# A change to a kernel

A Trainium2 kernel in raw Bass. Each change is traced through the code before it is run; then its result is given, and at the end why.

## The inputs

From the reference program:

~~~python
kernel_name = 'mk_conv_seq_d1_conv_nchw256_6c61c6'
~~~

The reference program's inputs, by name, type and shape:

~~~text
x: float32 [8, 256, 96, 96]
L0_conv_qkv_w: float32 [768, 256]
L0_conv_qkv_b: float32 [768]
L0_conv_proj_w: float32 [256, 256]
L0_conv_proj_b: float32 [256]
L0_conv_lpe_w: float32 [256, 1, 3, 3]
L0_conv_lpe_b: float32 [256]
L0_conv_lpe_scale: float32 [1]
L0_conv_rpb_table: float32 [529, 8]
L0_conv_ec_w: float32 [1, 1, 3, 3]
L0_conv_bn1_g: float32 [1]
L0_conv_bn1_b: float32 [1]
L0_conv_nl_w: float32 [1, 1]
L0_conv_nl_b: float32 [1]
L0_conv_fr_w: float32 [256, 256, 1, 1]
L0_conv_bn2_g: float32 [256]
L0_conv_bn2_b: float32 [256]
~~~

## The kernel

This version passes the check below. Parts that the changes do not touch are left out, as marked.

~~~python
import math
from contextlib import ExitStack
import numpy as np
import concourse.bass as bass
from concourse import mybir
from concourse.alu_op_type import AluOpType as ALU
ACT = mybir.ActivationFunctionType
AX = mybir.AxisListType
F32 = mybir.dt.float32
U32 = mybir.dt.uint32
C, H, W = 256, 96, 96
HEADS, WS, HD = 8, 12, 32
L = WS * WS
HL = L // 2
CT = C // 128
# ... lines 16 to 18 left out
NS = H // WS
NP = W // (2 * WS)
NT = NP * 4
# ... lines 22 to 27 left out
def shape_constants():
# ... lines 29 to 33 left out
    rowsum = dct.sum(1)
# ... lines 35 to 40 left out
    return {
# ... lines 42 to 45 left out
        "c_eye": f(np.eye(128)),
        "c_zero": f(np.zeros((128, CT * W))),
    }
def build(nc, a, out, B):
# ... lines 50 to 55 stand in the diff
            return ctx.enter_context(nc.sbuf_tensor(name, shape, F32))
        def sem(name):
            return ctx.enter_context(nc.semaphore(name))
        wqkv = sb("wqkv", [128, CT, 3 * C])
        wproj = sb("wproj", [128, CT, C])
        negbias = sb("negbias", [128, CT, LC, L])
        dct = sb("dct", [96, 97])
        meanm = sb("meanm", [96, 96])
        inv = sb("inv", [96, 96])
# ... lines 65 to 71 stand in the diff
        agg = sb("agg", [128, CT, B, 3])
        bn2 = sb("bn2", [128, 2, CT])
        bn2s = sb("bn2s", [128, 6, CT])
        tick = sb("tick", [128, 4])
        AH = sb("AH", [128, C * 96])
        xs = [sb(f"xs{i}", [128, CT, WS + 2, W]) for i in range(2)]
        WORKN = 18056
        work = sb("work", [128, WORKN])
        used = {}
        def carve(phase, *shape):
            n = int(np.prod(shape))
            at = used.get(phase, 0)
            used[phase] = at + n
            assert at + n <= WORKN, (phase, at + n)
            v = work[:, at:at + n]
            names = "abcd"[:len(shape)]
# ... lines 88 to 95 stand in the diff
        sp = [carve("a", LC, L) for _ in range(4)]
# ... lines 97 to 110 stand in the diff
        gs = [carve("f", 4, 96) for _ in range(2)]
        msb = [carve("f", 4) for _ in range(2)]
        xf0 = carve("f", H, 128)[0:96]
        xf1 = AH[0:96, 0:128 * 96].rearrange("p (h c) -> p h c", c=128)
        xf = [xf0, xf1]
        def upper(i):
            at = 128 * 96 + i * CT * 384
            return AH[:, at:at + CT * 384].rearrange("p (t n) -> p t n", t=CT)
# ... lines 119 to 121 left out
        stats = carve("f", CT, NG, 6)
        ag = carve("f", CT, 2)
        xg = [carve("n", 16, 96) for _ in range(8)]
        mm = carve("n", 2, 24)
        mx = carve("n", 4)
        emap = AH[0:96, 96 * 256 - 98 * B:].rearrange("p (b k) -> p b k", b=B)
# ... lines 128 to 133 stand in the diff
        band = carve("n", 3, 96)
        cmap = carve("n", B, 96)
        le = carve("n", B, 96)
        sc = carve("n", 32)
        st6 = carve("n", B, 6)
        accb = carve("n", B)
        ngb = carve("n", B)
        ones = carve("n", 96)
        ones96 = carve("n", 96)
        NB1 = AH[0:96, 0:128 * 96].rearrange("p (k c) -> p k c", c=128)
        NF = AH[:, 128 * 96:128 * 96 + 96 * 96].rearrange("p (k l) -> p k l", l=96)
        ps = ctx.enter_context(nc.psum_tensor("ps", [128, 8, 512], F32))
        psS = [ps[:, c % HG, L * (c // HG):L * (c // HG) + L] for c in range(LC)]
        psT = ps[:, 4, :].rearrange("p (h q) -> p h q", h=HG)
        psRow = 3
        psTL = ps[:, 5, 0:128]
        psTR = ps[:, 5, 128:128 + L]
        psO = ps[:, 6, 0:L]
        psM = 7
        S = {n: sem(n) for n in (
# ... lines 154 to 162 stand in the diff
        n_x = [sem(f"n_x{i}") for i in range(8)]
        f_in = [sem(f"f_in{i}") for i in range(8)]
        f_gelu = [sem(f"f_gelu{i}") for i in range(8)]
        f_out = [sem(f"f_out{i}") for i in range(8)]
        fb = [AH[:, 2304 * i:2304 * (i + 1)] for i in range(8)]
        NCONST, NTAPS, NBIAS = 13, 6, 2 * HG
        def bc(v, n):
            return v.rearrange("(a n) -> a n", a=1).broadcast_to([n, v.shape[0]])
        def wait_apart(eng, *waits):
            values = [v if isinstance(v, int) else eng.snap(v) for _, v in waits]
            for value in values:
                eng.compute_val(value)
            eng.wait_ge(S["consts_in"], 16 * NCONST)
            for (which, _), value in zip(waits, values):
                eng.wait_ge(which, value)
        NPC = 6
# ... lines 179 to 195 stand in the diff
                strip(i * 2 + 1, 1)
                strip(i * 2 + 2, 0)
            strip(NS - 1, 1, last=True)
        block = ctx.enter_context(nc.Block())
        @block.sync
        def _(sy):
            for dst, src in (
                (wqkv[:], a["wqkvT"].rearrange("(t p) n -> p t n", p=128)),
                (wproj[:], a["wprojT"].rearrange("(t p) n -> p t n", p=128)),
# ... lines 205 to 211 stand in the diff
                (bn2[:, 1, :], a["bn2_b"]),
# ... lines 213 to 218 stand in the diff
            def load_units(b, first):
                for ct in range(CT):
                    u = b * CT + ct
                    for g in range(8):
                        if not first or ct:
                            sy.wait_ge(S["n_st1"], u * 32 + 4 * (g + 1) - 32)
                        sy.dma_start(xg[g][0:96],
                                     x[bass.ds(b, 1), ct * 128 + 16 * g:ct * 128 + 16 * g + 16]
                                     .rearrange("b c h w -> h (b c) w")).then_inc(n_x[g], 16)
            load_units(0, True)
            if B > 1:
                with sy.Fori(1, B) as b:
                    load_units(b, False)
            def load_strip(b, s, par, where):
                xi = x[bass.ds(b, 1)].rearrange("b (t p) h w -> p (b t) h w", p=128)
                rows = [(0, s * WS - 1, 1), (1, s * WS, WS), (WS + 1, s * WS + WS, 1)]
                for at, r0, n in rows:
                    if (where == "top" and at == 0) or (where == "bottom" and at == WS + 1):
                        src = a["c_zero"].rearrange("p (t h w) -> p t h w", t=CT, h=1)
                        n = 1
                    else:
                        src = xi[:, :, bass.ds(r0, n), :]
# ... lines 241 to 258 stand in the diff
                    load_strip(b + 1, 0, 0, "top")
                    load_strip(b + 1, 1, 1, "inner")
                xi = x[bass.ds(b, 1)].rearrange("b (t p) h w -> p (b t) (h w)", p=128)
                yi = yscr[bass.ds(b, 1)].rearrange("b (t p) n -> p (b t) n", p=128)
                def load_x(g, par):
                    sy.dma_start(xc[par], xi[:, :, bass.ds(g * 384, 384)]).then_inc(S[f"xc_in{par}"], 16)
                def store_y(g, par):
                    wait_apart(sy, (S["y_ready"], b * NG + g + 1))
                    sy.dma_start(yi[:, :, bass.ds(g * 384, 384)], ys[par]).then_inc(S[f"y_out{par}"], 16)
                wait_apart(sy, (S["f1"], b * NCH + NCH))
                load_x(0, 0)
                load_x(1, 1)
                with sy.Fori(0, NG // 2 - 1) as i:
                    for par in range(2):
                        wait_apart(sy, (S["z_ready"], b * NG + i * 2 + par + 1))
# ... lines 274 to 277 left out
                wait_apart(sy, *[(S[f"y_out{par}"], b * (NG * 8) + NG * 8) for par in range(2)],
# ... lines 279 to 283 left out
            def load_f(b, first):
                yi = yscr[bass.ds(b, 1)].rearrange("b (t p) n -> p (b t) n", p=128)
                for k in range(8):
                    if not first:
                        sy.wait_ge(f_out[k], b * 16)
                    sy.dma_start(fb[k], yi[:, k // 4, 2304 * (k % 4):2304 * (k % 4 + 1)]).then_inc(f_in[k], 16)
# ... lines 290 to 294 left out
        def _(g):
# ... lines 296 to 299 left out
            g.memset(tick[:, 3:4], 0.0).then_inc(S["setup_pool"], 1)
# ... lines 301 to 319 left out
            g.wait_ge(S["bias_rows"], 16 * L)
            for j in range(HG):
                g.dma_start(negbias[:, :, j, :], bscr[0:128, j:j + HG + 1:HG, :]).then_inc(S["bias_in"], 16)
                g.dma_start(negbias[32 * j:32 * j + L - 128, :, HG, :],
                            bscr[128:L, j:j + HG + 1:HG, :]).then_inc(S["bias_in"], 16)
# ... lines 325 to 327 left out
            g.wait_ge(S["m_done"], 1)
            with g.Fori(0, B) as b:
                def strip(s, par, head=False, last=False, first=False):
                    n = b * NS + s
                    def windows(p):
                        src = xs[par if p < NP else 1 - par]
                        if p == NP:
                            wait_apart(g, (S[f"xs_in{1 - par}"], (n + par) * 24 + 48))
                        if p >= 2:
                            wait_apart(g, (S["piece"], (n * NP + p - 2) * NPC + 6))
# ... lines 338 to 342 left out
                        last.then_inc(S["xw_ready"], 1)
                    def normalise(t):
                        g.wait_ge(S["rden_ready"], n * NT + t + 1)
                        g.tensor_tensor(rest[t % 4][:, :, 0:L - 128], sp[t % 4][:, :, 0:L - 128],
                                        rden[t % 4].unsqueeze(2).broadcast_to([128, LC, L - 128]),
                                        ALU.mult).then_inc(S["norm_done"], 1)
                        g.tensor_tensor(sp[t % 4][:, :, L - 128:L], sp[t % 4][:, :, L - 128:L],
                                        rden[t % 4].unsqueeze(2).broadcast_to([128, LC, 128]),
                                        ALU.mult).then_inc(S["norm_done"], 1)
                    if first:
# ... lines 353 to 355 left out
                        for i in range(2):
                            g.memset(q_sb[i][:, :, 2 * L:QN], 0.0).then_inc(S["q_pad"], 1)
# ... lines 358 to 369 left out
                g.wait_ge(S["norm_done"], (b * (NS * NT) + NS * NT) * 2)
                g.tensor_tensor(tick[:, 0:1], tick[:, 3:4], tick[:, 3:4], ALU.add).then_inc(S["image_done"], 1)
                wait_apart(g, (S["image_done"], b * 4 + 4))
# ... lines 373 to 389 left out
        def _(act):
            act.wait_ge(S["consts_in"], 16 * NCONST)
            def b1_half(u):
                for q in range(32):
                    act.wait_ge(S["n_st1"], u * 32 + q + 1)
                    act.activation(NB1[:, :, 4 * q:4 * q + 4],
                                   ps[0:96, q % 3, 0:384].rearrange("p (c k) -> p k c", k=96),
                                   ACT.Copy).then_inc(S["n_b1"], 1)
# ... lines 398 to 406 left out
            freq_half(0, first=True)
# ... lines 408 to 411 left out
            for b in range(B):
                act.activation(cmap[0:96, b, :], ps[0:96, b // 4, 96 * (b % 4):96 * (b % 4) + 96],
                               ACT.Copy).then_inc(S["m_cmap"], 1)
# ... lines 415 to 419 left out
                               scale=sc[0:96, 13:14], accum_out=accb[0:96, b:b + 1]).then_inc(S["m_le"], 1)
            act.wait_ge(S["m_pool"], 1)
            act.activation(ngb[0:96], ps[0:96, 4, 0:B], ACT.Sigmoid, bias=sc[0:96, 3:4],
# ... lines 423 to 429 stand in the diff
                    def piece_out(i):
                        p, k = i // NPC, i % NPC
                        act.wait_ge(S["piece"], n * (NP * NPC) + i + 1)
# ... lines 433 to 436 left out
                        if k in (0, 2):
                            o = act.activation(q_sb[p % 2][:, hg, 0:2 * L], ps[:, psM, 0:2 * L], ACT.Identity,
                                               bias=nqb[:, hg:hg + 1], scale=-SCALE)
                        elif k in (1, 3):
                            o = act.activation(k_sb[p % 2][:, hg, :], ps[:, psM, 0:2 * L], ACT.Identity,
                                               bias=qb[:, 2 + hg:3 + hg])
                        else:
                            if p >= 2:
                                act.wait_ge(S["av"], n * NT + 4 * (p - 1))
                            o = act.activation(v_sb[p % 2][:, k - 4], ps[:, psM, 0:C + CT * HD], ACT.Copy)
# ... lines 447 to 453 left out
                    def pt_out(t):
                        act.wait_ge(S["ptrans"], n * NT + t + 1)
                        if t >= 2:
                            act.wait_ge(S["av"], n * NT + t - 1)
                        act.activation(pt[t % 2][:, 0:HG, 0:128], psT, ACT.Copy).then_inc(S["pt_a"], 1)
                    def o_out(t):
                        at, side = (t, par) if t >= 0 else (t + NT, 1 - par)
                        p, v, hg = at // 4, at // 2 % 2, at % 2
                        w0 = 2 * WS * p + WS * v
                        act.wait_ge(S["av"], n * NT + t + 1)
# ... lines 464 to 469 stand in the diff
                        exps(0)
                        for i in range(4, 6):
                            piece_out(i)
                        exps(1)
                        piece_out(6)
                        return
# ... lines 476 to 481 stand in the diff
                        for i in made[:1]:
                            piece_out(i)
                        pt_out(t)
                        for i in made[1:]:
                            piece_out(i)
# ... lines 487 to 492 stand in the diff
                act.activation(tick[:, 1:2], tick[:, 3:4], ACT.Copy).then_inc(S["image_done"], 1)
                act.wait_ge(S["image_done"], b * 4 + 4)
                def b1_out(q, par):
                    act.wait_ge(S["f1"], b * NCH + q + 1)
                    act.activation(b1[par][0:96], ps[0:96, par, 0:388].rearrange("p (c l) -> p c l", l=97),
                                   ACT.Copy).then_inc(S["b1_ready"], 1)
# ... lines 499 to 501 left out
                def h_out(q):
                    act.wait_ge(S["i1"], b * NCH + q + 1)
                    c0 = 4 * q % 128
                    act.activation(xf[4 * q // 128][:, :, c0:c0 + 4],
                                   ps[0:96, 4 + q % 2, 0:384].rearrange("p (c h) -> p h c", h=96),
                                   ACT.Copy).then_inc(S["h_ready"], 1)
# ... lines 508 to 517 left out
                def y_out(g_, par, free):
# ... lines 519 to 521 left out
                    act.activation(ys[par], ps[:, 4 + 2 * par:6 + 2 * par, 0:384], ACT.Copy).then_inc(S["y_ready"], 1)
# ... lines 523 to 537 left out
                                   bias=bn2s[:, 5, k // 4:k // 4 + 1]).then_inc(f_gelu[k], 1)
        @block.vector
        def _(v):
# ... lines 541 to 547 stand in the diff
                    base = u * 8
                    for kk in range(24):
                        v.wait_ge(S["n_f"], u * 24 + kk + 1)
# ... lines 551 to 557 left out
                    v.tensor_scalar(mx[:, 2:3], mx[:, 0:1], 1e-6, None, ALU.add).then_inc(S["n_chain"], 1)
# ... lines 559 to 561 left out
                    v.tensor_copy(rrep, mx[:, 2:3].broadcast_to([128, 32])).then_inc(S["n_r"], 1)
# ... lines 563 to 572 left out
                    else:
                        v.wait_ge(S["n_chain"], base - 1)
                        v.tensor_tensor(eb, eb, emt, ALU.add).then_inc(S["n_chain"], 1)
# ... lines 576 to 584 left out
            v.tensor_scalar(esum[:], esum[:], 1.0 / C, None, ALU.mult).then_inc(S["n_ec"], 1)
# ... lines 586 to 594 left out
            v.tensor_scalar(sc[0:96, 16:17], sc[0:96, 2:3], 1.0 / W, None, ALU.mult).then_inc(S["m_band"], 1)
# ... lines 596 to 605 left out
            v.tensor_tensor(sc[0:96, 10:11], sc[0:96, 9:10], sc[0:96, 6:7], ALU.add).then_inc(S["m_var_in"], 1)
# ... lines 607 to 613 left out
            v.wait_ge(S["m_ng"], 1)
            link(v.tensor_scalar(ngb[0:96], ngb[0:96], sc[0:96, 4:5], None, ALU.mult))
            v.wait_ge(S["m_sig"], 1)
            v.tensor_tensor(mask[:], le[0:96], ngb[0:96].unsqueeze(2).broadcast_to([96, B, 96]),
                            ALU.mult).then_inc(S["m_done"], 1)
            v.wait_ge(S["bias_in"], 16 * NBIAS)
            v.tensor_scalar(negbias[:], negbias[:], -1.0, None, ALU.mult).then_inc(S["setup_vec"], 1)
            v.wait_ge(S["setup_vec"], 2)
            v.wait_ge(S["m_done"], 1)
            with v.Fori(0, B) as b:
                def strip(s, par, head=False, last=False, first=False):
                    n = b * NS + s
                    def scores_out(t):
                        waits = [(S["scores"], n * NT + t + 1)]
                        if t >= 4:
                            waits.append((S["ptrans"], n * NT + t - 3))
                        wait_apart(v, *waits)
                        for c in range(LC):
                            v.tensor_tensor_reduce(
                                out=sp[t % 4][:, c, :], in0=psS[c],
                                in1=negbias[:, t % 2, c, :], scale=1.0, scalar=BIG, op0=ALU.add, op1=ALU.min,
# ... lines 635 to 638 left out
                    def pt_out(t):
                        v.wait_ge(S["prest"], n * NT + t + 1)
                        if not head or t >= 2:
                            v.wait_ge(S["av"], n * NT + t - 1)
                        v.tensor_copy(pt[t % 2][:, 0:HG, 128:L], psTL.rearrange("p (h q) -> p h q", h=HG)
# ... lines 644 to 683 stand in the diff
                        recip(0)
# ... lines 685 to 716 stand in the diff
                v.wait_ge(S["image_done"], b * 4 + 4)
                def centre(q, par):
                    v.wait_ge(S["f2"], b * NCH + q + 1)
# ... lines 720 to 723 left out
                def gated(q, par):
                    v.wait_ge(S["gate_ready"], b * NCH + q + 1)
                    v.tensor_tensor(gs[par][0:96], ps[0:96, 2 + par, 0:384].rearrange("p (c l) -> p c l", l=96),
                                    tg[par][0:96], ALU.mult).then_inc(S["g_ready"], 1)
# ... lines 728 to 736 left out
                def z_out(g_, par):
                    v.wait_ge(S[f"xc_in{par}"], b * (NG * 8) + (g_ - par) * 8 + 16)
                    v.wait_ge(S["zps"], b * NG + g_ + 1)
                    v.tensor_tensor(zs[par], ps[:, 2 * par:2 * par + 2, 0:384], xc[par], ALU.add).then_inc(S["z_ready"], 1)
# ... lines 741 to 755 left out
                for ct in range(CT):
                    v.bn_aggr(ag[:, ct, :], stats[:, ct].rearrange("p g s -> p (g s)")).then_inc(S["agg_step"], 1)
                v.wait_ge(S["agg_step"], base + 2)
                for ct in range(CT):
                    dst = agg[:, ct, bass.ds(b, 1), :].rearrange("p b s -> p (b s)")
                    v.tensor_copy(dst[:, 1:2], ag[:, ct, 0:1]).then_inc(S["agg_step"], 1)
                    v.tensor_scalar(dst[:, 2:3], ag[:, ct, 1:2], float(HW), None, ALU.mult).then_inc(S["agg_step"], 1)
# ... lines 763 to 782 left out
        def _(pe):
            def mmul(o, l, r, start=True, stop=True):
                return nc.tensor.matmul(o, l, r, start=start, stop=stop)
            pe.wait_ge(S["consts_in"], 16 * NCONST)
# ... lines 787 to 829 left out
            for b in range(B):
                last = nc.tensor.transpose(ps[0:96, 4 + b // 4, 96 * (b % 4):96 * (b % 4) + 96], esum[:, b, :],
                                           eye[0:96, 0:96])
            last.then_inc(S["n_et"], 1)
            pe.wait_ge(S["m_band"], 1)
            for g in range(0, B, 4):
                nb = min(4, B - g)
                for d in range(3):
                    last = mmul(ps[0:96, g // 4, 0:96 * nb], band[0:96, d], emap[:, g:g + nb, d:d + 96],
# ... lines 839 to 841 left out
            mmul(ps[0:96, 2, 0:1], ones96[0:96], sc[0:96, 7:8]).then_inc(S["m_mean"], 1)
            pe.wait_ge(S["m_var_in"], 1)
            mmul(ps[0:96, 3, 0:1], ones96[0:96], sc[0:96, 10:11]).then_inc(S["m_var"], 1)
# ... lines 845 to 850 stand in the diff
                    n = b * NS + s
                    def piece(i):
                        p, k = i // NPC, i % NPC
                        if k == 0:
                            pe.wait_ge(S["xw_ready"], n * NP + p + 1)
                        if i:
                            pe.wait_ge(S["piece_out"], n * (NP * NPC) + i)
                        xp = xw[p % 2]
                        if k < 4:
                            at = 128 * (2 * (k % 2) + k // 2)
                            for kt in range(CT):
                                last = mmul(ps[:, psM, 0:2 * L], wqkv[:, kt, at:at + 128], xp[:, kt, :],
                                            start=kt == 0, stop=kt == CT - 1)
                        else:
                            t0 = L * (k - 4)
                            for kt in range(CT):
                                mmul(ps[:, psM, 0:C], xp[:, kt, t0 + L - 128:t0 + L], wqkv[:, kt, 2 * C:3 * C],
                                     start=kt == 0, stop=kt == CT - 1)
                            for kt in range(CT):
                                wv = wqkv[:, kt, 2 * C:3 * C].rearrange("p (g j d) -> p g j d", g=CT, j=HG)
                                for j in range(HG):
                                    last = mmul(ps[32 * j:32 * j + 32, psM, C:C + CT * HD], xp[:, kt, t0:t0 + 32],
                                                wv[:, :, j, :], start=kt == 0, stop=kt == CT - 1)
                        last.then_inc(S["piece"], 1)
                    def before_scores(t):
                        p, hg = t // 4, t % 2
                        pe.wait_ge(S["piece_out"], (n * NP + p) * NPC + 2 * hg + 2)
                        if t >= 1:
                            pe.wait_ge(S["sb_ready"], n * 80 + LC * t)
                    def few_scores(t):
                        p, v, hg = t // 4, t // 2 % 2, t % 2
                        for j in range(HG):
                            last = mmul(psS[HG][32 * j:32 * j + 32],
# ... lines 884 to 894 stand in the diff
                            last.then_inc(S["scores"], 1)
                    def transposes(t):
                        pe.wait_ge(S["norm_done"], n * 2 * NT + 2 * t + 2)
                        if not head or t >= 1:
                            pe.wait_ge(S["pt_a"], n * NT + t)
                            pe.wait_ge(S["pt_d"], n * 2 * NT + 2 * t)
                        nc.tensor.transpose(psTL, sp[t % 4][:, HG, L - 128:L], eye[:])
                        nc.tensor.transpose(psTR[:, 0:128], rest[t % 4][:, 0:HG].rearrange("p h k -> p (h k)"), eye[:])
                        for j in range(HG):
                            last = nc.tensor.transpose(psT[:, j, :], sp[t % 4][:, j, L - 128:L], eye[:])
                        last.then_inc(S["ptrans"], 1)
                    def few_transposes(t):
                        for j in range(HG):
                            last = mmul(psTR[32 * j:32 * j + 32, 128:L], rest[t % 4][32 * j:32 * j + 32, HG],
                                        eye[32 * j:32 * j + 32, 32 * j:32 * j + L - 128])
                        last.then_inc(S["prest"], 1)
                    def before_attend(t):
                        pe.wait_ge(S["pt_a"], n * NT + t + 1)
                        pe.wait_ge(S["pt_d"], n * 2 * NT + 2 * t + 2)
                        pe.wait_ge(S["piece_out"], (n * NP + t // 4) * NPC + 5 + t // 2 % 2)
                        if not head or t >= 1:
                            pe.wait_ge(S["o_out"], n * NT + t)
                    def attend(t):
                        at = t % NT
                        p, v, hg = at // 4, at // 2 % 2, at % 2
                        for j in range(HG):
                            ch = 128 * hg + 32 * j
                            mmul(psO[32 * j:32 * j + 32], v_sb[p % 2][:, v, ch:ch + 32], pt[t % 2][:, j, :],
                                 start=True, stop=False)
                    def attend_few(t):
                        at = t % NT
                        p, v, hg = at // 4, at // 2 % 2, at % 2
                        for j in range(HG):
                            few = slice(32 * j, 32 * j + L - 128)
# ... lines 929 to 947 stand in the diff
                            piece(i)
                        for t in range(3):
                            before_scores(t)
                            score(t, signal=False)
                            few_scores(t).then_inc(S["scores"], 1)
                        for i in range(4, 6):
                            piece(i)
                        before_scores(3)
                        piece(6)
                        few_scores(3)
# ... lines 958 to 976 stand in the diff
                            before_scores(t + 4)
                        if not (head and t == 0):
                            before_attend(t - 1)
                            attend(t - 1)
                        few_transposes(t)
                        if not (head and t == 0):
                            attend_few(t - 1)
                        if not (last and t + 4 >= NT):
                            few_scores(t + 4)
                    if last:
# ... lines 987 to 999 stand in the diff
                pe.wait_ge(S["image_done"], b * 4 + 4)
                def f1(q):
                    if q >= 2:
                        pe.wait_ge(S["b1_ready"], b * NCH + q - 1)
                    for i in range(4):
                        last = mmul(ps[0:96, q % 2, 97 * i:97 * i + 97], A[:, 4 * q + i, :], dct[:])
                    last.then_inc(S["f1"], 1)
                def f2(q):
# ... lines 1008 to 1010 left out
                    mmul(ps[0:96, 2 + q % 2, 0:384], dct[:, 0:96], b1[q % 2][0:96, :, 0:96])
                    mmul(ps[0:96, 2 + q % 2, 384:388], meanm[:], b1[q % 2][0:96, :, 96]).then_inc(S["f2"], 1)
# ... lines 1013 to 1072 left out
def kernel(**inputs):
# ... lines 1074 to 1076 left out
    B = arrays["x"].shape[0]
# ... lines 1078 to 1084 left out
~~~

## The check

Each version is built for the chip and then run in the instruction-level simulator with its race detector on. The run must end, and the outputs must be finite and agree with the reference within bounds. A version can fail by a data race, a semaphore race, a deadlock, NaN or inf, wrong values, a read of memory that it has not written, or a refusal by the build. The simulator fills memory that was never written with NaN and refuses most reads of bytes that still belong to an earlier tile. The race detector takes semaphore waits and drains, with what follows from them, as order. Queue order serves between TensorE's matmuls and transposes, except in the row-tile case below; on another engine it does not order a compute instruction's write after an earlier compute instruction's read, whatever the distance. It also counts as data races, when nothing orders them, two engines on one PSUM bank and 32-partition quadrant, reads included; two matmuls from different row tiles of one tiling mode into one bank and quadrant; and two Pool instructions in which different Q7 cores both read or both write the same 16 partitions, the cores being counted from each operand's start partition. A wait on an engine's compute instruction covers its earlier compute instructions. Most reads of SBUF or PSUM bytes last written under another tensor's name are refused, padding included.

## Change 1, to the kernel above

~~~diff
--- before.py
+++ after.py
@@ -50,6 +50,7 @@
     NSTRIP = B * NS
     yscr = nc.dram_tensor("y_scratch", [B, C, HW], F32, kind="Internal").ap()
     bscr = nc.dram_tensor("bias_scratch", [L, HEADS, L], F32, kind="Internal").ap()
+    mscr = nc.dram_tensor("mask_scratch", [B, 96, 96], F32, kind="Internal").ap()
     x = a["x"]
     with ExitStack() as ctx:
         def sb(name, shape):
@@ -65,7 +66,7 @@
         eye = sb("eye", [128, 128])
         qb = sb("qb", [128, 6])
         nqb = sb("nqb", [128, CT])
-        pb = sb("pb", [96, C])
+        pb = sb("pb", [128, CT])
         lw = sb("lw", [128, CT, 9])
         lb = sb("lb", [128, CT])
         mask = sb("mask", [96, B, 96])
@@ -88,8 +89,7 @@
             return v if len(shape) == 1 else v.rearrange(
                 f"p ({' '.join(names)}) -> p {' '.join(names)}", **dict(zip(names[1:], shape[1:])))
         A = AH[0:96, :].rearrange("p (c h) -> p c h", h=96)
-        xwin = carve("a", 2, CT, 2 * L)
-        xw = [xwin[:, i] for i in range(2)]
+        xw = [carve("a", CT, 2 * L) for _ in range(2)]
         q_sb = [carve("a", CT, QN) for _ in range(2)]
         k_sb = [carve("a", CT, 2 * L) for _ in range(2)]
         v_sb = [carve("a", 2, C + CT * HD) for _ in range(2)]
@@ -97,14 +97,12 @@
         pt = [carve("a", HG + 1, L) for _ in range(2)]
         rest = [carve("a", LC, 32) for _ in range(4)]
         ostrip = [carve("a", CT, WS, W) for _ in range(2)]
-        HS = WS // 2
-        lpe = [carve("a", CT, HS, W) for _ in range(2)]
-        lpe_end = xwin.rearrange("p i t n -> p (i t n)").rearrange("p (t h w) -> p t h w", t=CT, h=HS)
+        HS = 4
+        lpe = [carve("a", CT, HS * W) for _ in range(WS // HS)]
+        maskb = [carve("a", HS * W) for _ in range(WS // HS)]
         mn = [carve("a", LC) for _ in range(4)]
         den = [carve("a", LC) for _ in range(4)]
         rden = [carve("a", LC) for _ in range(4)]
-        mrow = carve("a", WS)
-        rowt = [carve("a", C) for _ in range(2)]
         wfr = carve("f", CT, C)
         b1 = [carve("f", 4, 97) for _ in range(2)]
         tg = [carve("f", 4, 96) for _ in range(2)]
@@ -128,6 +126,7 @@
         erows = carve("n", 2304)
         emt = AH[0:96, 224 * 96:225 * 96]
         esum = AH[0:96, 225 * 96:(225 + B) * 96].rearrange("p (b l) -> p b l", b=B)
+        mimg = AH[0:96, 0:B * 96].rearrange("p (b w) -> p b w", b=B)
         rrep = carve("n", 32)
         shift = carve("n", 3, 96)
         taps = carve("n", 9)
@@ -154,9 +153,9 @@
             "consts_in taps_in setup_vec setup_pool bias_rows bias_in "
             "n_st1 n_b1 n_st2 n_f n_chain n_r n_e n_erow n_emt n_et n_ec "
             "m_band m_conv m_cmap m_chain m_mean_in m_mean m_var_in m_var m_sqrt_in m_sqrt m_ab m_le m_pool "
-            "m_ng m_sig m_done "
+            "m_ng m_sig m_done m_mt m_mo m_scr "
             "wfr_in q_pad xs_in0 xs_in1 xw_ready piece piece_out scores sb_ready exp_done rden_ready norm_done "
-            "ptrans prest pt_a pt_d av o_out lpe_step row_ps row_mask a_row mrow_ready image_done "
+            "ptrans prest pt_a pt_d av o_out lpe_step mask_in0 mask_in1 mask_in2 row_ps z_done zt_ps zt_out image_done "
             "f1 b1_ready f2 abs_ready tg_ready gate_ready g_ready i1 h_ready xc_in0 xc_in1 zps z_ready yps y_ready "
             "stat y_out0 y_out1 agg_step "
             "bnf_step bnf_sqrt_in bnf_sqrt bnf_ready").split()}
@@ -179,17 +178,17 @@
         def pieces_at(t, last):
             p, k = (t + 1) // 4 + 1, (t + 1) % 4
             return [] if last and p >= NP else [NPC * p + i for i in ((0,), (1, 2), (3,), (4, 5))[k]]
-        def row_at(t):
-            return t - 2 if 2 <= t < 8 else t - 4 if t >= 10 else None
-        def rows_before(t):
-            return sum(row_at(i) is not None for i in range(t))
-        def taps_at(t, head, last):
-            share = lambda i, n: list(range(18 * i // n, 18 * (i + 1) // n))
+        NU = 2 * WS // HS
+        def unit_at(t):
+            return divmod(t - 2, 2) if 2 <= t < 2 + 2 * NU else None
+        def steps_at(t, head, last):
+            part = lambda at, p: [(at, p, k) for k in range(19)]
+            late = part(-1, 1)[9:] + part(-1, 2)
+            own = part(0, 0) + (part(0, 1) + part(0, 2) if last else part(0, 1)[:9])
             if t < 8:
-                return [] if head else [(1, k) for k in share(t, 8)]
-            if not last:
-                return [(0, k) for k in share(t - 8, 8)]
-            return [(0, k) for k in share(t - 8, 5)] if t < 13 else [(1, k) for k in share(t - 13, 3)]
+                return [] if head else late[29 * t // 8:29 * (t + 1) // 8]
+            cuts = [0, 4, 8, 12, 16, 20, 29, 38, 57] if last else [28 * i // 8 for i in range(9)]
+            return own[cuts[t - 8]:cuts[t - 7]]
         def each_strip(eng, strip):
             strip(0, 0, head=True)
             with eng.Fori(0, NS // 2 - 1) as i:
@@ -205,7 +204,6 @@
                 (dct[:], a["c_dct"]), (meanm[:], a["c_mean"]), (inv[:], a["c_inv"]),
                 (eye[:], a["c_eye"]),
                 (qb[:], a["qkv_b"]),
-                (pb[:], bc(a["proj_b"], 96)),
                 (lw[:], a["lpe_w"].rearrange("(t p) n -> p t n", p=128)),
                 (lb[:], a["lpe_b"]),
                 (bn2[:, 0, :], a["bn2_g"]),
@@ -213,6 +211,8 @@
                 (shift[0:96], a["c_shift"].rearrange("p (a b) -> p a b", a=3)),
             ):
                 sy.dma_start(dst, src).then_inc(S["consts_in"], 16)
+            sy.dma_start(pb[:], a["proj_b"].rearrange("(t p) -> p t", p=128),
+                         allow_slow_non_contiguous=True).then_inc(S["consts_in"], 16)
             for dst, src in ((taps[0:96], a["ec_w"]), (sc[0:96, 0:1], a["bn1_g"]), (sc[0:96, 1:2], a["bn1_b"]),
                              (sc[0:96, 2:3], a["nl_w"]), (sc[0:96, 3:4], a["nl_b"]), (sc[0:96, 4:5], a["lpe_scale"])):
                 sy.dma_start(dst, bc(src, 96)).then_inc(S["taps_in"], 16)
@@ -241,18 +241,31 @@
                     sy.dma_start(xs[par][:, :, at:at + n, :], src).then_inc(S[f"xs_in{par}"], 16)
             def after_strip(b, s):
                 n = b * NS + s
-                wait_apart(sy, (S["xw_ready"], n * NP - NP), (S["lpe_step"], n * 36 - 36))
+                wait_apart(sy, (S["xw_ready"], n * NP - NP), (S["lpe_step"], n * 57 - 57))
             load_strip(0, 0, 0, "top")
             load_strip(0, 1, 1, "inner")
-            sy.wait_ge(S["m_done"], 1)
+            sy.wait_ge(S["m_mo"], (B + 3) // 4)
+            sy.dma_start(mscr.rearrange("b h w -> h b w"), mimg).then_inc(S["m_scr"], 16)
+            sy.wait_ge(S["m_scr"], 16)
+            def load_mask(b, s, first=False):
+                n = b * NS + s
+                for p in range(WS // HS):
+                    if not first:
+                        wait_apart(sy, (S["lpe_step"], n * 57 - 57 + 19 * (p + 1)))
+                    sy.dma_start(maskb[p], mscr[bass.ds(b, 1), bass.ds(s * WS + HS * p, HS), :]
+                                 .rearrange("b h w -> b (h w)").broadcast_to([128, HS * W])).then_inc(S[f"mask_in{p}"], 16)
             def image(b, last):
+                load_mask(b, 0, first=True)
                 with sy.Fori(1, NS // 2 - 1) as i:
                     for par in range(2):
+                        load_mask(b, i * 2 + par - 1)
                         after_strip(b, i * 2 + par)
                         load_strip(b, i * 2 + par, par, "inner")
                 for par, where in enumerate(("inner", "bottom")):
+                    load_mask(b, NS - 2 + par - 1)
                     after_strip(b, NS - 2 + par)
                     load_strip(b, NS - 2 + par, par, where)
+                load_mask(b, NS - 1)
                 wait_apart(sy, (S["image_done"], b * 4 + 4))
                 sy.dma_start(wfr, a["wfrT"].rearrange("(t p) n -> p t n", p=128)).then_inc(S["wfr_in"], 16)
                 if not last:
@@ -423,7 +436,12 @@
                            scale=sc[0:96, 16:17]).then_inc(S["m_ng"], 1)
             act.wait_ge(S["m_le"], B)
             act.activation(le[0:96], le[0:96], ACT.Sigmoid, scale=-1.0, bias=1.0).then_inc(S["m_sig"], 1)
-            act.wait_ge(S["m_done"], 1)
+            for g in range(0, B, 4):
+                nb = min(4, B - g)
+                act.wait_ge(S["m_mt"], g // 4 + 1)
+                act.activation(mimg[:, g:g + nb].rearrange("p b w -> p (b w)"), ps[0:96, 6 + g // 4, 0:96 * nb],
+                               ACT.Copy).then_inc(S["m_mo"], 1)
+            act.activation(tick[:, 1:2], tick[:, 3:4], ACT.Copy).then_inc(S["zt_out"], 1)
             with act.Fori(0, B) as b:
                 def strip(s, par, head=False, last=False, first=False):
                     n = b * NS + s
@@ -464,6 +482,12 @@
                         act.activation(ostrip[side][:, hg, :, w0:w0 + WS],
                                        psO.rearrange("p (h w) -> p h w", w=WS), ACT.Identity,
                                        bias=qb[:, 4 + hg:5 + hg]).then_inc(S["o_out"], 1)
+                    def zt_out(m, u, bank, y):
+                        c, ct = u // 2, u % 2
+                        act.wait_ge(S["zt_ps"], m * NU + u + 1)
+                        act.activation(A[:, 128 * ct:128 * ct + 128, bass.ds(y + HS * c, HS)],
+                                       ps[0:96, bank, :].rearrange("p (h c) -> p c h", h=HS),
+                                       ACT.Copy).then_inc(S["zt_out"], 1)
                     if first:
                         for i in range(4):
                             piece_out(i)
@@ -476,6 +500,9 @@
                     for t in range(NT):
                         if not (last and t + 2 >= NT):
                             exps(t + 2)
+                        unit = None if head else unit_at(t)
+                        if unit and unit[1]:
+                            zt_out(n - 1, unit[0], psRow, s * WS - WS)
                         if not (head and t < 2):
                             o_out(t - 2)
                         made = pieces_at(t, last)
@@ -487,6 +514,9 @@
                     if last:
                         o_out(NT - 2)
                         o_out(NT - 1)
+                        for u in range(NU):
+                            zt_out(n, u, 2 + u % 2, s * WS)
+                        act.wait_ge(S["zt_out"], n * NU + NU + 1)
                 strip(0, 0, first=True)
                 each_strip(act, strip)
                 act.wait_ge(S["o_out"], b * (NS * NT) + NS * NT)
@@ -541,7 +571,6 @@
             v.wait_ge(S["consts_in"], 16 * NCONST)
             v.tensor_scalar(nqb[:], qb[:, 0:CT], -SCALE, None, ALU.mult).then_inc(S["setup_vec"], 1)
             v.wait_ge(S["setup_pool"], 5)
-            v.tensor_copy(tick[:, 2:3], tick[:, 3:4]).then_inc(S["a_row"], 1)
             with v.Fori(0, B) as b:
                 for ct in range(CT):
                     u = b * CT + ct
@@ -644,40 +673,39 @@
                                       [:, :, 0:L - 128]).then_inc(S["pt_d"], 1)
                         v.tensor_copy(pt[t % 2][:, HG, :], psTR).then_inc(S["pt_d"], 1)
                     taps_order = [4, 0, 1, 2, 3, 5, 6, 7, 8]
-                    def lpe_step(half, k):
-                        m, side = (n, par) if half == 0 or last_half else (n - 1, 1 - par)
-                        dst = lpe_end if last_half else lpe[half]
+                    def lpe_step(at, part, k):
+                        m, side = (n, par) if at == 0 else (n - 1, 1 - par)
+                        dst = lpe[part].rearrange("p t (h w) -> p t h w", w=W)
+                        if k == 18:
+                            v.wait_ge(S[f"mask_in{part}"], m * 16 + 16)
+                            v.wait_ge(S["lpe_step"], m * 57 + 19 * part + 18)
+                            v.tensor_tensor(lpe[part], lpe[part], maskb[part].unsqueeze(1).broadcast_to([128, CT, HS * W]),
+                                            ALU.mult).then_inc(S["lpe_step"], 1)
+                            return
                         ct, tap = k % 2, taps_order[k // 2]
                         dy, dx = tap // 3, tap % 3
-                        y0 = HS * half
-                        if k == 0 and half == 0:
-                            v.wait_ge(S[f"xs_in{par}"], (n - par) * 24 + 48)
-                        if k == 0 and last_half:
-                            v.wait_ge(S["piece"], (n * NP + NP) * NPC)
+                        y0 = HS * part
+                        if k == 0:
+                            if part == 0:
+                                v.wait_ge(S[f"xs_in{par}"], (n - par) * 24 + 48)
+                            if at == 0 and not head:
+                                v.wait_ge(S["zt_ps"], (m - 1) * NU + 2 * part + 2)
                         if tap == 4:
                             v.tensor_scalar(dst[:, ct], xs[side][:, ct, y0 + 1:y0 + 1 + HS, :], lw[:, ct, 4:5],
                                             lb[:, ct:ct + 1], ALU.mult, ALU.add).then_inc(S["lpe_step"], 1)
                             return
-                        v.wait_ge(S["lpe_step"], m * 36 + (18 * half + k - 1))
+                        v.wait_ge(S["lpe_step"], m * 57 + 19 * part + k - 1)
                         w0, w1 = max(0, 1 - dx), min(W, W + 1 - dx)
                         v.scalar_tensor_tensor(dst[:, ct, :, w0:w1],
                                                xs[side][:, ct, y0 + dy:y0 + dy + HS, w0 + dx - 1:w1 + dx - 1],
                                                lw[:, ct, tap:tap + 1], dst[:, ct, :, w0:w1],
                                                ALU.mult, ALU.add).then_inc(S["lpe_step"], 1)
-                    def row_masked(m, r, bank):
-                        v.wait_ge(S["row_ps"], m * WS + r + 1)
-                        if r == 0:
-                            v.wait_ge(S["mrow_ready"], m + 1)
-                        v.scalar_tensor_tensor(rowt[r % 2][0:96], ps[0:96, bank, C:2 * C], mrow[0:96, r:r + 1], pb[:],
-                                               ALU.mult, ALU.add).then_inc(S["row_mask"], 1)
-                    def row_added(m, r, bank, y):
-                        v.wait_ge(S["row_mask"], m * WS + r + 1)
-                        v.tensor_tensor(A[:, :, bass.ds(y, 1)].rearrange("p c h -> p (c h)"), ps[0:96, bank, 0:C],
-                                        rowt[r % 2][0:96], ALU.add).then_inc(S["a_row"], 1)
-                    def mask_rows(y):
-                        v.tensor_copy(mrow[0:96], mask[:, bass.ds(b, 1), bass.ds(y, WS)]
-                                      .rearrange("p b h -> p (b h)")).then_inc(S["mrow_ready"], 1)
-                    last_half = False
+                    def z_sum(m, u, bank):
+                        c, ct = u // 2, u % 2
+                        v.wait_ge(S["lpe_step"], m * 57 + 19 * c + 19)
+                        v.wait_ge(S["row_ps"], m * NU + u + 1)
+                        v.scalar_tensor_tensor(lpe[c][:, ct], ps[:, bank, 0:HS * W], pb[:, ct:ct + 1], lpe[c][:, ct],
+                                               ALU.add, ALU.add).then_inc(S["z_done"], 1)
                     if first:
                         for t in range(3):
                             scores_out(t)
@@ -685,32 +713,25 @@
                         recip(1)
                         return
                     for t in range(NT):
-                        if t == 0 and not head:
-                            mask_rows(s * WS - WS)
                         if not (head and t == 0):
                             pt_out(t - 1)
                         if not (last and t + 3 >= NT):
                             scores_out(t + 3)
-                        steps = taps_at(t, head, last)
-                        last_half = last and t >= 13
-                        r = None if head else row_at(t)
-                        for half, k in steps[:2]:
-                            lpe_step(half, k)
-                        if r is not None:
-                            row_masked(n - 1, r, psRow)
-                            row_added(n - 1, r, psRow, s * WS - WS + r)
+                        steps = steps_at(t, head, last)
+                        for step in steps[:3]:
+                            lpe_step(*step)
+                        unit = None if head else unit_at(t)
+                        if unit and not unit[1]:
+                            z_sum(n - 1, unit[0], psRow)
                         if not (last and t + 2 >= NT):
                             recip(t + 2)
-                        for half, k in steps[2:]:
-                            lpe_step(half, k)
+                        for step in steps[3:]:
+                            lpe_step(*step)
                     if last:
                         pt_out(NT - 1)
-                        v.wait_ge(S["a_row"], n * WS + 1)
-                        mask_rows(s * WS)
-                        for r in range(WS):
-                            row_masked(n, r, r % 4)
-                            row_added(n, r, r % 4, s * WS + r)
-                        v.wait_ge(S["a_row"], n * WS + WS + 1)
+                        for u in range(NU):
+                            z_sum(n, u, u % 2)
+                        v.wait_ge(S["z_done"], n * NU + NU)
                 strip(0, 0, first=True)
                 each_strip(v, strip)
                 v.tensor_copy(tick[:, 2:3], tick[:, 3:4]).then_inc(S["image_done"], 1)
@@ -845,6 +866,12 @@
             pe.wait_ge(S["m_le"], B)
             mmul(ps[0:96, 4, 0:B], ones96[0:96], accb[0:96]).then_inc(S["m_pool"], 1)
             pe.wait_ge(S["m_done"], 1)
+            for g in range(0, B, 4):
+                for b in range(g, min(B, g + 4)):
+                    last = nc.tensor.transpose(ps[0:96, 6 + g // 4, 96 * (b - g):96 * (b - g) + 96], mask[:, b, :],
+                                               eye[0:96, 0:96])
+                last.then_inc(S["m_mt"], 1)
+            pe.wait_ge(S["m_mo"], (B + 3) // 4)
             pe.wait_ge(S["setup_vec"], 2)
             with pe.Fori(0, B) as b:
                 def strip(s, par, head=False, last=False, first=False):
@@ -884,11 +911,11 @@
                                         q_sb[p % 2][32 * j:32 * j + 32, hg, L * v + 128:L * v + 160],
                                         k_sb[p % 2][32 * j:32 * j + 32, hg, L * v:L * v + L])
                         return last
-                    def score(t, rows=None, signal=True):
+                    def score(t, free=None, signal=True):
                         p, v, hg = t // 4, t // 2 % 2, t % 2
                         for j in range(HG):
-                            if j == psRow and rows is not None:
-                                pe.wait_ge(S["a_row"], rows)
+                            if j == psRow and free is not None:
+                                pe.wait_ge(*free)
                             last = mmul(psS[j], q_sb[p % 2][32 * j:32 * j + 32, hg, L * v:L * v + 128],
                                         k_sb[p % 2][32 * j:32 * j + 32, hg, L * v:L * v + L])
                         if signal:
@@ -929,19 +956,27 @@
                             last = mmul(psO[32 * j:32 * j + 32], v_sb[p % 2][few, v, C + HD * hg:C + HD * hg + HD],
                                         pt[t % 2][few, HG, :], start=False, stop=True)
                         last.then_inc(S["av"], 1)
-                    def row(m, r, bank, side, ends=False):
-                        if r == 0:
+                    def project(m, u, bank, side):
+                        c, ct = u // 2, u % 2
+                        if u == 0:
                             pe.wait_ge(S["o_out"], m * NT + NT)
-                        if r % HS == 0:
-                            pe.wait_ge(S["lpe_step"], m * 36 + 18 * (r // HS) + 18)
-                        src = lpe[r // HS] if r < HS or not ends else lpe_end
-                        for ct in range(CT):
-                            nc.tensor.transpose(ps[0:96, bank, C + 128 * ct:C + 128 * ct + 128], src[:, ct, r % HS, :],
-                                                eye[:])
-                        for ct in range(CT):
-                            last = mmul(ps[0:96, bank, 0:C], ostrip[side][:, ct, r, :], wproj[:, ct, :],
-                                        start=ct == 0, stop=ct == CT - 1)
+                        for kt in range(CT):
+                            last = mmul(ps[:, bank, 0:HS * W], wproj[:, kt, 128 * ct:128 * ct + 128],
+                                        ostrip[side][:, kt, HS * c:HS * c + HS, :].rearrange("p h w -> p (h w)"),
+                                        start=kt == 0, stop=kt == CT - 1)
                         last.then_inc(S["row_ps"], 1)
+                    def turn(m, u, bank):
+                        c, ct = u // 2, u % 2
+                        pe.wait_ge(S["z_done"], m * NU + u + 1)
+                        for i in range(HS):
+                            last = nc.tensor.transpose(ps[0:96, bank, 128 * i:128 * i + 128],
+                                                       lpe[c][:, ct, W * i:W * i + W], eye[:])
+                        last.then_inc(S["zt_ps"], 1)
+                    def row_bank_free(t):
+                        done = unit_at(t - 1)
+                        if head or done is None:
+                            return None
+                        return (S["zt_out"], (n - 1) * NU + done[0] + 2) if done[1] else (S["z_done"], (n - 1) * NU + done[0] + 1)
                     if first:
                         pe.wait_ge(S["q_pad"], b * 6 + 6)
                         for i in range(4):
@@ -958,19 +993,23 @@
                         return
                     for t in range(NT):
                         if not (last and t + 3 >= NT):
-                            score(t + 3, None if head else (n - 1) * WS + rows_before(t) + 1)
+                            score(t + 3, row_bank_free(t))
                         made = pieces_at(t, last)
                         for i in made[:1]:
                             piece(i)
                         if head and t == 0:
                             before_scores(4)
                         transposes(t)
-                        r = None if head else row_at(t)
-                        if r is not None:
+                        unit = None if head else unit_at(t)
+                        if unit:
                             if not (last and t + 3 >= NT):
                                 pe.wait_ge(S["sb_ready"], n * 80 + LC * (t + 3) + psRow + 1)
-                            pe.wait_ge(S["a_row"], (n - 1) * WS + r + 1)
-                            row(n - 1, r, psRow, 1 - par)
+                            elif row_bank_free(t):
+                                pe.wait_ge(*row_bank_free(t))
+                            if unit[1]:
+                                turn(n - 1, unit[0], psRow)
+                            else:
+                                project(n - 1, unit[0], psRow, 1 - par)
                         for i in made[1:]:
                             piece(i)
                         if not (last and t + 4 >= NT) and not (head and t == 0):
@@ -987,13 +1026,17 @@
                         before_attend(NT - 1)
                         attend(NT - 1)
                         attend_few(NT - 1)
-                        for r in range(WS):
-                            if r < 4:
-                                pe.wait_ge(S["a_row"], n * WS + 1)
-                            else:
-                                pe.wait_ge(S["a_row"], n * WS + r - 2)
-                            row(n, r, r % 4, par, ends=True)
-                        pe.wait_ge(S["a_row"], n * WS + WS + 1)
+                        pe.wait_ge(S["zt_out"], n * NU + 1)
+                        for u in range(NU + 1):
+                            if u < NU:
+                                if u >= 2:
+                                    pe.wait_ge(S["z_done"], n * NU + u - 1)
+                                project(n, u, u % 2, par)
+                            if u >= 1:
+                                if u >= 3:
+                                    pe.wait_ge(S["zt_out"], n * NU + u - 1)
+                                turn(n, u - 1, 2 + (u - 1) % 2)
+                        pe.wait_ge(S["zt_out"], n * NU + NU + 1)
                 strip(0, 0, first=True)
                 each_strip(pe, strip)
                 mmul(ps[0:96, psM, 0:1], eye[:, 0:96], eye[:, 0:1]).then_inc(S["image_done"], 1)
~~~

### Trace

**Step 1. The hunks in order.**
- `mscr`: new DRAM scratch [B,96,96].
- `pb`: [96,C] becomes [128,CT].
- `xw`: two separate carves, and the `xwin` alias goes.
- `HS = 4`, three `lpe` tiles and three `maskb`; `lpe_end`, `mrow` and `rowt` go.
- `mimg` on `AH[0:96, 0:B*96]`.
- Semaphores: `a_row`, `row_mask`, `mrow_ready` go; `m_mt m_mo m_scr mask_in0..2 z_done zt_ps zt_out` come.
- `unit_at`, `steps_at` replace the row and tap schedules.
- Sync: `pb` load, the mask store, `load_mask`, factor 36 becomes 57.
- Activation: mask copy out of banks 6 and 7, a tick into `zt_out`, and `zt_out` writes `A`.
- Vector: 19 steps per part, then `z_sum`.
- PE: mask transposes, `project`, `turn`, `row_bank_free`, new tail on banks 0-3.

**Step 2. Space in phase "a".** QN is unprinted. The reads reach `L*v+160` = 304, so 304 is taken. Floats: xw 1152, q 1216, k 1152, v 1280, sp 2880, pt 1440, rest 640, ostrip 4608, lpe 3*768 = 2304, maskb 1152, mn/den/rden 60. The total is 17884, or 71536 bytes, against 18056 floats, or 72224 bytes. It fits. `pb` shrinks outside `work`.

**Step 3. Does `consts_in` still reach 16*13?** One load of `pb` leaves the tuple and one follows it, so the count is unchanged. The new source, `(t p) -> p t`, gives channel 128t+p at `pb[p,t]`, as `pb[:, ct:ct+1]` needs. It has one-element runs; `allow_slow_non_contiguous=True` is passed. Whether the builder takes that name is not printed.

**Step 4. The mask's path.** `mask` is [w,b,h], since the old `mrow` multiplied rows with w on partitions. PE waits `m_done` and transposes into banks 6 and 7 (B up to 8), Activation waits `m_mt` and writes `mimg[h,b,w]`, sync waits `m_mo` and stores into `mscr[b,h,w]`, then waits `m_scr` 16 before any read. `maskb[p]` holds rows s*12+4p to +3 as (h w) on 128 partitions. Orientation is right. PE waits `m_mo` before `psO` and `psM` reuse those banks.

**Step 5. Is `mimg` overwritten while its DMA reads?** The writer is Activation's `zt_out` into `A`. It waits `zt_ps`, PE waits `z_done`, Vector's `z_sum` follows the k=18 step, and that waits `mask_in`, whose DMA was issued after `m_scr`. The chain closes it. The same chain orders Activation's `A` writes in later images behind the `y_out` waits, because `load_mask(b, 0, first=True)` comes after them on sync.

**Step 6. `maskb` reuse.** Sync loads s=0, then 1,2,3,4 in the loop (i=1,2), then 5, 6 and 7, so eight loads each. Vector waits `m*16+16`. The load for strip n waits `n*57-57+19*(p+1)`, exactly strip n-1's multiply on that part. `after_strip` for the next strip needs n*57, the same value as part 2's wait, so no new hold-up of `xs`. The offset of `maskb` is 16672 to 17824. The printed "f" carves sum to about 15412; lines 119 to 121 are not visible, but the sync waits precede the load.

**Step 7. Step counts and dependences.** `late` has 10+19 = 29, `own` 19+9 = 28, sum 57; the last strip has 57 of its own. Step k reads what k-2 wrote, and the wait for `19*part+k-1` increments covers it. k=18 waits for all 18. `z_sum` waits 19c+19: unit 2 at t=6 needs part 1, finished at t=2; unit 4 at t=10 needs part 2, finished at t=7.

**Step 8. Can a new part overwrite `lpe` while PE transposes it?** For `at == 0` the line waits `(m-1)*NU + 2*part + 2`, both turns of that part. In the last strip part 2 starts at t=15, after the turn at t=13. For `at == -1`, part 2, there is no own wait: the strip is n-1 and the old reader is strip n-2's turn, issued at t=13 of strip n-1. Vector has since waited `scores` from later PE instructions, which cover it.

**Step 9. Bank 3 in the steady loop.** At t=2 PE runs `score(5)`, waits `sb_ready` for column group 3, then `project` unit 0. At t=3 `score(6)` waits `z_done` (n-1)*6+1 before j=3, then `turn` waits `sb_ready` and `z_done`. At t=4 `row_bank_free` gives `zt_out` (n-1)*6+2: one initial tick, earlier units, unit 0. At t=13 of the last strip no score is issued and the `elif` waits `z_done`. Every hand-over has a wait.

**Step 10. Deadlock?** `zt_out` on Activation at t waits for `turn(t)`, which sits after `transposes(t)` and the first piece; these need `pt_a` of t-1 and `piece_out` of t-1, both earlier on Activation. `turn` needs Vector's `scores_out(t+3)`, and this needs `ptrans` of t-1. Vector's `z_sum` follows its `scores_out`. `project` unit 0 at t=2 needs all 16 `o_out`, the last made at Activation's t=1. No cycle appears.

**Step 11. The tail.** PE waits `zt_out` n*6+1. Projects use banks 0,1,0,1,0,1 and turns 2,3,2,3,2,3. At u=2 it waits `z_done` n*6+1 (bank 0 read); at u=3 `zt_out` n*6+2 (bank 2 read); at u=6 `zt_out` n*6+5, unit 3 out of bank 3. Vector's score reads of banks 0-3 precede through `norm_done`. Activation's `o_out(14)` and `o_out(15)` come before its `zt_out` units.

**Step 12. Values and legality.** `project` gives [c_out, 384 pixels] in fp32, inside one bank, which the Trainium skill's PSUM page limits to 512. `z_sum` has one PSUM input; that page warns against two. `turn` puts [w, 128i+c]; the copy's `p (h c) -> p c h` matches `A[w,c,y+4c']`. The sum is projection + bias + mask*lpe, as before.

**Step 13. The tick.** Activation reads `tick[:, 3:4]`, written by Pool. Vector waits `setup_pool` 5, then leads to `m_done`, PE and `m_mt`, so the read is ordered. `image_done` on Activation follows `zt_out` n*6+7, so `f1` sees a complete `A`.

**Step 14. Weighing.** No fault was found. The riskiest new access is Activation's write of `A` over `mimg` and old `AH` contents, closed by the k=18 wait on `mask_in`. What remains is the unprinted lines and the DMA keyword. The forecast is a pass.

Verdict before the run: it passes the check (chance of passing: 82 in 100).

### Result

The version passed the check. It also gave the right result on a Trainium2 chip.

## Why change 1 passed

A near version failed with a semaphore race:

~~~text
SemaphoreRace: DVE (I-5939) waits for semaphore $155 mask_in >= 16, which can be met by SP (I-252) (incremented it to 16) and also by SP (I-262) (incremented it to 48): on hardware the wait may pass after either.
~~~

From that version to this one:

~~~diff
--- before.py
+++ after.py
@@ -156,5 +156,5 @@
             "m_ng m_sig m_done m_mt m_mo m_scr "
             "wfr_in q_pad xs_in0 xs_in1 xw_ready piece piece_out scores sb_ready exp_done rden_ready norm_done "
-            "ptrans prest pt_a pt_d av o_out lpe_step mask_in row_ps z_done zt_ps zt_out image_done "
+            "ptrans prest pt_a pt_d av o_out lpe_step mask_in0 mask_in1 mask_in2 row_ps z_done zt_ps zt_out image_done "
             "f1 b1_ready f2 abs_ready tg_ready gate_ready g_ready i1 h_ready xc_in0 xc_in1 zps z_ready yps y_ready "
             "stat y_out0 y_out1 agg_step "
@@ -254,5 +254,5 @@
                         wait_apart(sy, (S["lpe_step"], n * 57 - 57 + 19 * (p + 1)))
                     sy.dma_start(maskb[p], mscr[bass.ds(b, 1), bass.ds(s * WS + HS * p, HS), :]
-                                 .rearrange("b h w -> b (h w)").broadcast_to([128, HS * W])).then_inc(S["mask_in"], 16)
+                                 .rearrange("b h w -> b (h w)").broadcast_to([128, HS * W])).then_inc(S[f"mask_in{p}"], 16)
             def image(b, last):
                 load_mask(b, 0, first=True)
@@ -678,5 +678,5 @@
                         dst = lpe[part].rearrange("p t (h w) -> p t h w", w=W)
                         if k == 18:
-                            v.wait_ge(S["mask_in"], m * 48 + 16 * part + 16)
+                            v.wait_ge(S[f"mask_in{part}"], m * 16 + 16)
                             v.wait_ge(S["lpe_step"], m * 57 + 19 * part + 18)
                             v.tensor_tensor(lpe[part], lpe[part], maskb[part].unsqueeze(1).broadcast_to([128, CT, HS * W]),
~~~

The change can most easily break where three mask loads are in flight together. `load_mask` issues one DMA into each `maskb[p]`, and for the first strip no wait stands between them. The near version counted all three on one `mask_in`, and Vector waited for `m * 48 + 16 * part + 16`. Its message says that a wait for 16 can be met by the SP increment to 16 and also by the one to 48. That wait value fits strip 0, part 0. The two SP instructions are likely the first and third load.

The skill's DMA page gives the rule: completion is not FIFO per issuing engine, and two DMAs in flight must not share a semaphore when a wait is meant to pass after only one of them. The count could reach 16 before `maskb[0]` had landed.

Here each part counts on `S[f"mask_in{p}"]`, and Vector waits `m * 16 + 16`. The next load of part p waits for `n * 57 - 57 + 19 * (p + 1)`. That is the previous strip's multiply on that part, which had itself waited for the earlier load. So each of these semaphores has one load in flight. An image's first load skips this wait, but sync has already waited for the previous image's `image_done`.

The trace in hindsight. The forecast was right. Step 6 decided the mask loads: eight loads per part per image, each held behind the previous strip's multiply on that part. It used this to protect the bytes of `maskb` and did not draw the semaphore conclusion, that one load per count is in flight. Step 14 therefore ranked another access, `A` over `mimg`, as the riskiest. 

Step 2 took QN as 304 from the reads. Steps 3, 5 and 6 lean on what is not printed: the builder's acceptance of `allow_slow_non_contiguous=True`, part of the `y_out` waits, and three lines among the "f" carves. The pass settles the keyword and the space. Step 6 compared `maskb` with phase "f" only. Phase "n" is ordered before the first load by `m_done`, `m_mt`, `m_mo` and `m_scr`.

To carry over. When a change adds several DMA loads that are in flight together, check that each in-flight buffer that is waited for separately has its own semaphore (loads that are only waited for all together, as on `consts_in`, may share one), and that its next load waits for a consumer that had already waited for the previous one.
